# A change to a kernel

A Trainium2 kernel in raw Bass. Each change is traced through the code before it is run; then its result is given, and at the end why.

## The inputs

From the reference program:

~~~python
kernel_name = 'mk_adaln_ffn_d1_seqx_r2_412dc3'
~~~

The reference program's inputs, by name, type and shape:

~~~text
x: float32 [32, 128, 512]
itok_B_0_63: int32 [32]
L0_cond_W: float32 [64, 512, 512]
L0_cond_b: float32 [64, 512]
L0_ffn_w_gate: float32 [1536, 512]
L0_ffn_w_up: float32 [1536, 512]
L0_ffn_w_down: float32 [512, 1536]
~~~

## The kernel

This version passes the check below. Parts that the changes do not touch are left out, as marked.

~~~python
from contextlib import ExitStack
import concourse.bass as bass
from concourse import mybir
B, S, H = 32, 128, 512
CATS = 64
INNER = 1536
BLOCK = 32
P = 128
CHUNK = 512
CHUNKS = B * S // CHUNK
BPC = CHUNK // S
KH = H // P
NT = INNER // P
ROW = NT * CHUNK
PIECE_TILES = 3
PIECE = PIECE_TILES * CHUNK
Q = NT // PIECE_TILES
PIECES = Q * CHUNKS
WCOLS = INNER * H // P
WBLOCKS = WCOLS // BLOCK
TILE_BLOCKS = 512 // BLOCK
SLICES = 3
WSLICES = WCOLS // 512
BANKS = 6
PASS1 = (6, 5, 6, 5, 6, 6, 0, 0)
LEAD = 8
RING = 4
SPILLED = 19
KEPT = PIECES - SPILLED
AHEAD = 6
# ... lines 31 to 36 stand in the diff
ROUND = 1.5 * 2.0 ** 23
ROUND32 = ROUND * 32
RMAX = bass.bass_isa.ReduceOp.max
def adaln_ffn(nc, x, cats, cond_w, cond_b, w_gate, w_up, w_down, out):
    f32, f16, i16 = mybir.dt.float32, mybir.dt.float16, mybir.dt.int16
    i32, u16, bf16 = mybir.dt.int32, mybir.dt.uint16, mybir.dt.bfloat16
    ALU, ACT, AX = mybir.AluOpType, mybir.ActivationFunctionType, mybir.AxisListType
# ... lines 44 to 47 left out
    with ctx:
        arena = ctx.enter_context(nc.sbuf_tensor("arena", [P, 207 * 1024], mybir.dt.uint8))
        base = nc.sbuf_base - 207 * 1024
        def place(name, offset, shape, dt):
            return nc.alloc_sbuf_tensor_at(name, [P] + shape, dt, offset=base + offset)
        K = 1024
        wt_gate = place("wt_gate", 0, [2, KH, INNER], f16)
        prod_ring = place("prod_ring", 0, [RING, PIECE], f32)
        prod_kept = place("prod_kept", 24 * K, [KEPT - 2 * RING, PIECE], f32)
        cond_head = place("cond_head", 24 * K, [CHUNKS - 1, KH, CHUNK], f32)
        xq_head = place("xq_head", 24 * K, [CHUNKS - 1, 2, KH, CHUNK], f16)
        bias_rows = place("bias_rows", 80 * K, [H], f32)
# ... lines 60 to 65 stand in the diff
        act_codes = place("act_codes", 0, [PIECES, PIECE], i16)
        wt_up = place("wt_up", 96 * K, [2, KH, INNER], f16)
        wt_down = place("wt_down", 120 * K, [2, NT, H], f16)
        w_ring = place("w_ring", 96 * K, [BPC, KH, H], f32)
        x_ring = place("x_ring", 128 * K, [BPC, H], f32)
# ... lines 71 to 78 stand in the diff
        back_ring = place("back_ring", R, [AHEAD, PIECE], f32)
        cond_last = place("cond_last", R + 48 * K, [1, KH, CHUNK], f32)
        xq_last = place("xq_last", R + 48 * K, [1, 2, KH, CHUNK], f16)
        up_ring = place("up_ring", R, [AHEAD, PIECE], f32)
        umag = place("umag", 96 * K, [MSLOTS, PIECE], i16)
        junk = place("junk", 108 * K, [2, PIECE], bf16)
        o_even = place("o_even", 96 * K, [Q, 2, PIECE_TILES, CHUNK], f16)
        o_odd_head = place("o_odd_head", R + 44 * K, [Q // 2, 2, PIECE_TILES, CHUNK], f16)
        o_odd_tail = place("o_odd_tail", 0, [Q // 2, 2, PIECE_TILES, CHUNK], f16)
        gate_odd = place("gate_odd", R, [PIECE], f32)
        ocode = place("ocode", R + 6 * K, [2, PIECE], i16)
# ... lines 90 to 93 left out
        C = R + 56 * K
        wstep = place("wstep", C, [3, WBLOCKS], f32)
        wrecip = place("wrecip", C + 2304, [3, WBLOCKS], f32)
        ident32 = place("ident32", C + 4608, [P], f32)
        ident16 = place("ident16", C + 5120, [P], f16)
# ... lines 99 to 107 stand in the diff
        NS = 48
        scal = place("scal", C + 6816, [NS], f32)
        cat_id = place("cat_id", C + 7008, [B], i32)
        assert C + 7136 <= 207 * K
        def cond_chunk_at(i):
            last = isinstance(i, int) and i == CHUNKS - 1
            return cond_last[:, 0:1, :, :] if last else cond_head[:, bass.ds(i, 1), :, :]
        def xq_at(i, part):
            last = isinstance(i, int) and i == CHUNKS - 1
            return xq_last[:, 0:1, part, :, :] if last else xq_head[:, bass.ds(i, 1), part, :, :]
        def act_piece(n):
            return act_codes[:, bass.ds(n, 1), :].rearrange("p a n -> p (a n)")
        def gate_piece(j):
            return (j + LEAD) % PIECES
        def product_at(j):
            if j >= PIECES - RING:
# ... lines 124 to 151 left out
        psum = [ctx.enter_context(nc.psum_tensor(f"bank{n}", [P, CHUNK], f32)) for n in range(6)]
        wt_bank = ctx.enter_context(nc.psum_tensor("wt_bank", [P, 2, KH, P], f16))
        bias_bank = ctx.enter_context(nc.psum_tensor("bias_bank", [P, 512], f32))
        def down_bank(h, r):
            if h == 0:
                return psum[r][:, :]
            if r < 2:
                return psum[BPC + r][:, :]
# ... lines 160 to 182 stand in the diff
        gate_in = [sem(f"gate_in{n}") for n in range(RING)]
        code_made, sig_made, sigq_made = sem("code_made"), sem("sig_made"), sem("sigq_made")
        neg_made, mag_vector, mag_scalar = sem("neg_made"), sem("mag_vector"), sem("mag_scalar")
        product_made = sem("product_made")
        product_out = [sem(f"product_out{n}") for n in range(RING)]
        back_in = [sem(f"back_in{n}") for n in range(AHEAD)]
        act_made = sem("act_made")
        up_in = [sem(f"up_in{n}") for n in range(AHEAD)]
        umag_made, max_used = sem("umag_made"), sem("max_used")
        up_again_in = [sem(f"up_again_in{n}") for n in range(2)]
        gate_again_in = [sem(f"gate_again_in{n}") for n in range(2)]
        sgn_made, signed_made = sem("sgn_made"), sem("signed_made")
        ucode_made, prod_used = sem("ucode_made"), sem("prod_used")
        ocode_made, ohigh_made, o_ready = sem("ocode_made"), sem("ohigh_made"), sem("o_ready")
        xres_in = [sem(f"xres_in{n}") for n in range(2)]
        y_out_done = [sem(f"y_out_done{n}") for n in range(2)]
        ky_made = sem("ky_made")
        out_done, y_made, piece_used = sem("out_done"), sem("y_made"), sem("piece_used")
        third_coded, third_high, third_ready = sem("third_coded"), sem("third_high"), sem("third_ready")
        part_max, all_max = sem("part_max"), sem("all_max")
        scalar_step, scale_ready = sem("scalar_step"), sem("scale_ready")
# ... lines 204 to 206 left out
        w_mul = [scalar_column() for _ in range(3)]
        w_div = [scalar_column() for _ in range(3)]
        s_x, k_x = scalar_column(), scalar_column()
# ... lines 210 to 227 left out
        def _(sp):
            def load_x_batch(i, r, first):
# ... lines 230 to 234 left out
                sp.dma_start(x_ring[:, r, :],
                             x_flat[bass.ds(b, 1), :, :].rearrange("a s d -> (a s) d")).then_inc(x_in[r], 16)
            def load_w_batch(i, r, first):
# ... lines 238 to 240 left out
                if not first:
                    sp.wait_ge(cond_done, b - BPC + 1)
# ... lines 243 to 252 left out
            def load_chunk(i, gate_part):
                for r in range(BPC):
                    load_x_batch(i, r, False)
                    load_w_batch(i, r, False)
                    if gate_part is not None and r % 2 == 1:
                        at = SLICES * (gate_part + r // 2)
                        sp.dma_start(wf[:, at:at + SLICES, :], wg_view[:, at:at + SLICES, :]).then_inc(wgate_in, 16)
            load_chunk(1, 0)
# ... lines 261 to 274 stand in the diff
                n = gate_piece(j)
                sp.wait_ge(stage_out[n % Q % 2], stored(n, 0))
                sp.dma_start(gate_ring[:, j % RING, :], piece_rows(gate_dram, n)).then_inc(gate_in[j % RING], 16)
# ... lines 278 to 284 stand in the diff
                sp.wait_ge(code_made, j + 1)
                load_gate(j + RING)
                if 1 <= j <= SPILLED:
# ... lines 288 to 326 left out
            def finish_chunk(i, pairs_left, last):
                for r in range(BPC):
                    if r < pairs_left:
                        used = held(sp, Q * i + 2 * Q + r + 2)
                        sp.wait_ge(idx_in, 16)
                        sp.wait_ge(ucode_made, used)
                        sp.wait_ge(sgn_made, used)
# ... lines 334 to 341 left out
            with sp.Fori(0, CHUNKS - 3) as i:
                finish_chunk(i, BPC, False)
            finish_chunk(CHUNKS - 3, 1, False)
            finish_chunk(CHUNKS - 2, 0, False)
            finish_chunk(CHUNKS - 1, 0, True)
            for r in range(2):
# ... lines 348 to 360 stand in the diff
            for which in range(PROD + 1):
                over_partitions(which)
        @block.scalar
        def _(act):
            act.dma_start(cat_row[0:CATS, :], cats.rearrange("(a n) -> a n", a=1).to_broadcast([CATS, B]))\
                .then_inc(bias_in, 16)
            act.dma_start(bias_rows[0:CATS, :], cond_b).then_inc(bias_in, 16)
            def copy_xt(i, r, first):
                b = BPC * i + r
                act.wait_ge(x_turned, b + 1)
                if not first or r >= 2:
# ... lines 372 to 410 stand in the diff
                if n % PIECE_TILES == 0 and (not first or q >= 2):
                    act.wait_ge(stage_out[q % 2], done)
                    act.wait_ge(piece_maxed, Q * i + q - 1)
                act.wait_ge(tile_done, t + 1)
                nc.scalar.activation(stage[:, q % 2, n % PIECE_TILES, :], psum[n % BANKS][:, :], ACT.Copy)\
                    .then_inc(tile_copied, 1)
                if n % PIECE_TILES == PIECE_TILES - 1:
                    act.wait_ge(tile_copied, t + 1)
                    act.dma_start(piece_rows(dram, Q * i + q - side * PIECES),
# ... lines 420 to 437 stand in the diff
            for i in range(1, 4):
                gate_chunk(i, False, 1, False)
            gate_chunk(4, False, 2, True)
# ... lines 441 to 456 left out
            def code_magnitude(j):
# ... lines 458 to 460 left out
                nc.scalar.activation(cmag[:, j % 2, :], code[:, j % 2, :], ACT.Abs).then_inc(mag_scalar, 1)
            j = 0
            for c in range(CHUNKS):
                for n in range(NT):
                    copy_tile(CHUNKS + c, n, False, up_dram, 1)
# ... lines 466 to 472 stand in the diff
                        sigmoid(j)
                        if mag_by_act(j):
                            code_magnitude(j)
                        j += 1
            assert j == PIECES
            def up_magnitude(k):
                if k < 2:
                    src = stage[:, k, :, :].rearrange("p t c -> p (t c)")
                else:
                    act.wait_ge(up_in[up_slot(k - 2)], 16 * ((k - 2) // AHEAD) + 16)
                    src = up_ring[:, up_slot(k - 2), :]
                if k >= MSLOTS:
                    act.wait_ge(max_used, k - MSLOTS + 1)
                nc.scalar.activation(umag[:, k % MSLOTS, :], src, ACT.Abs, scale=k_u).then_inc(umag_made, 1)
# ... lines 487 to 489 left out
            def up_codes(i, first):
                for q in range(Q):
# ... lines 492 to 499 left out
                    nc.scalar.activation(ocode[:, q % 2, :], up_again(q), ACT.Copy, scale=k_u)\
                        .then_inc(ucode_made, 1)
            act.wait_ge(umag_made, PIECES)
            up_codes(0, True)
            with act.Fori(1, CHUNKS) as i:
# ... lines 505 to 511 stand in the diff
                if not first or r >= 2:
                    pe.wait_ge(x_copied, b - 1)
                for k in range(KH):
# ... lines 515 to 538 stand in the diff
                mm = nc.tensor.matmul(bias_bank[:, m * B:(m + 1) * B], bias_rows[0:CATS, m * P:(m + 1) * P],
                                      onehot[0:CATS, :], start=True, stop=True)
            mm.then_inc(bias_summed, 1)
            cond_chunk(0, True, False)
            with pe.Fori(1, CHUNKS - 1) as i:
                cond_chunk(i, False, False)
            cond_chunk(CHUNKS - 1, False, True)
            def tile_matmul(i, c, n, wt, first):
# ... lines 547 to 549 left out
                bank = psum[n % BANKS]
                for k in range(KH):
# ... lines 552 to 556 left out
                    nc.tensor.matmul(bank[:, :], w_hi, x_lo, start=False, stop=False)
                    mm = nc.tensor.matmul(bank[:, :], w_lo, x_hi, start=False, stop=(k == KH - 1))
                mm.then_inc(tile_done, 1)
            def gate_chunk(i):
                first = isinstance(i, int) and i == 0
# ... lines 562 to 576 stand in the diff
            for n in range(NT):
                tile_matmul(2 * CHUNKS - 1, CHUNKS - 1, n, wt_up, False)
            def down_tile(h, q, r, t):
                k, bank = PIECE_TILES * q + t, down_bank(h, r)
                o_hi, o_lo = (o_slot(h, q)[:, part, t, r * P:(r + 1) * P] for part in range(2))
# ... lines 582 to 584 left out
            def first_piece():
                for t in range(PIECE_TILES):
# ... lines 587 to 590 left out
                    for r in range(BPC):
                        mm = down_tile(0, 0, r, t)
                mm.then_inc(piece_used, 1)
            def down_quarter(i, h, q, first):
                pe.wait_ge(o_ready, Q * i + q + 1)
                for r in range(BPC):
                    if q == 0 and not first:
                        pe.wait_ge(y_made, BPC * (i - 2) + r + 1)
                    for t in range(PIECE_TILES):
                        mm = down_tile(h, q, r, t)
                    if q == Q - 1:
                        mm.then_inc(out_done, 1)
# ... lines 603 to 609 stand in the diff
                    if h == 0 and q == 0:
                        first_piece()
                    else:
# ... lines 613 to 618 left out
        def _(dve):
            steps = [0]
            def link(ins):
                steps[0] += 1
# ... lines 623 to 630 stand in the diff
                            ALU.is_equal).then_inc(onehot_made, 1)
            def weight_steps(w, which):
                link(V.tensor_scalar(wstep[:, w, :], wstep[:, w, :], 1.0 / W_QMAX, TINY, ALU.mult, ALU.max))
                link(V.reciprocal(wrecip[:, w, :], wstep[:, w, :]))
                V.tensor_reduce(pm[which], wstep[:, w, :], AX.X, ALU.max).then_inc(part_max, 1)
            def weight_scale(w, which):
# ... lines 637 to 640 left out
                link(V.tensor_scalar(tmp[2].bitcast(i32), e_i, -1.0, 268.0, ALU.mult, ALU.add))
                link(V.tensor_scalar(mul_i, tmp[2].bitcast(i32), 23, None, ALU.logical_shift_left))
                link(V.tensor_scalar(tmp[2].bitcast(i32), e_i, 14.0, None, ALU.subtract))
                steps[0] += 1
# ... lines 645 to 667 stand in the diff
                V.tensor_tensor(cond_chunk_at(i)[:, :, :, r * S:(r + 1) * S].rearrange("p a k s -> p (a k) s"),
# ... lines 669 to 680 stand in the diff
                dve.wait_ge(cond_copied, BPC * i + BPC)
                V.tensor_reduce(cond_max[:, bass.ds(i, 1)],
                                cond_chunk_at(i).rearrange("p a k s -> p (a k s)"),
# ... lines 684 to 690 stand in the diff
                V.tensor_reduce(wstep[:, 0, m * part:(m + 1) * part],
                                wf[:, SLICES * m:SLICES * (m + 1), :].rearrange("p n (g e) -> p (n g) e", e=BLOCK),
                                AX.X, ALU.max, apply_absolute_value=True).then_inc(wblocks_maxed, 1)
            def after_chunk_3(r):
                if r == 0:
                    gate_blocks(3)
                if r == 1:
                    dve.wait_ge(wblocks_maxed, KH)
# ... lines 699 to 728 stand in the diff
                count = KH + i if k is None else k + 1
                high, low = (xq_at(i, h)[:, :, ks, :].rearrange("p a k s -> p (a k s)") for h in range(2))
                V.tensor_scalar(high, code, ROUND32, ROUND32, ALU.add, ALU.subtract).then_inc(xhigh_made, 1)
                dve.wait_ge(xhigh_made, count)
                V.tensor_tensor(low, code, high, ALU.subtract).then_inc(xq_ready, 1)
                dve.wait_ge(xq_ready, count)
            def x_codes(i):
                whole = cond_chunk_at(i).rearrange("p a k s -> p (a k s)")
                V.tensor_scalar(xcode[:, :], whole, k_x, None, ALU.mult).then_inc(xcode_made, 1)
                dve.wait_ge(xcode_made, i + 1)
                split_codes(i)
            def piece_max(i, q, side):
                dve.wait_ge(tile_copied, NT * (CHUNKS * side + i) + PIECE_TILES * (q + 1))
                V.tensor_reduce(tile_max[:, side, bass.ds(Q * i + q, 1)], stage[:, q % 2, :, :].rearrange("p t c -> p (t c)"),
                                AX.X, ALU.max, apply_absolute_value=True).then_inc(piece_maxed, 1)
# ... lines 744 to 750 left out
            def down_blocks(i):
                dve.wait_ge(wdown_tile_in, 16 * i + 16)
                V.tensor_reduce(wstep[:, 2, bass.ds(i * (WBLOCKS // KH), WBLOCKS // KH)],
                                wd_tile[:, :].rearrange("p (g e) -> p g e", e=BLOCK),
                                AX.X, ALU.max, apply_absolute_value=True).then_inc(wdown_maxed, 1)
            def gate_chunk(i, w):
                it = i if w == 1 else i - 4
                last = isinstance(i, int) and i == CHUNKS - 1
                if not last:
# ... lines 760 to 767 stand in the diff
                        piece_max(i, q, 0)
                if w == 1:
                    down_blocks(i)
            def late_chunk(i, w, which):
                piece_max(i, 0, 0)
                weight_steps(w, which)
# ... lines 774 to 794 stand in the diff
            dve.wait_ge(wup_in, 16)
            link(V.tensor_reduce(wstep[:, 1, :], wf[:, :, :].rearrange("p n (g e) -> p (n g) e", e=BLOCK),
                                 AX.X, ALU.max, apply_absolute_value=True))
# ... lines 798 to 809 left out
            def step_from_max(which, values, unit, step, factor, meanwhile=None):
                V.tensor_reduce(pm[which], values, AX.X, ALU.max).then_inc(part_max, 1)
# ... lines 812 to 817 left out
                V.tensor_scalar(factor, tmp[1], unit, None, ALU.mult).then_inc(scale_ready, 1)
# ... lines 819 to 824 left out
            V.tensor_copy(tmp[1], s_x).then_inc(scale_ready, 1)
            step_from_max(GATE, tile_max[:, 0, :], tmp[2], s_g, k_g)
            def code_magnitude(j):
# ... lines 828 to 830 left out
                V.tensor_scalar(cmag[:, j % 2, :], code[:, j % 2, :], -1.0, None, ALU.mult).then_inc(neg_made, 1)
                dve.wait_ge(neg_made, mags_to(j))
                V.tensor_tensor(cmag[:, j % 2, :], code[:, j % 2, :], cmag[:, j % 2, :], ALU.max).then_inc(mag_vector, 1)
            def max_step(j):
# ... lines 835 to 845 left out
                if SPILLED + RING <= j < PIECES - RING:
                    at = j - SPILLED - RING
                    dve.wait_ge(tile_done, NT * (CHUNKS + -(-(6 * at + 6) // 8)))
                V.tensor_tensor_reduce(product_at(j), cmag[:, j % 2, :], sigq[:, :], 1.0, 0.0, ALU.mult, ALU.max,
                                       p_max[:, j:j + 1]).then_inc(product_made, 1)
            def act_step(m):
                n = gate_piece((SPILLED + m) % PIECES)
                used = -(-(3 * (n + 1) - 24) // 8)
                if used > 0 and 3 * n < 80:
                    dve.wait_ge(tile_done, NT * (CHUNKS + min(used, CHUNKS - 1)))
                if m >= RING:
                    dve.wait_ge(act_made, m - 2)
                if m < KEPT:
                    src = product_at(SPILLED + m)
                else:
                    k = m - KEPT
                    dve.wait_ge(back_in[back_slot(k)], 16 * (k // AHEAD) + 16)
                    src = back_ring[:, back_slot(k), :]
                V.tensor_scalar(act_piece(n), src, k_p, None, ALU.mult).then_inc(act_made, 1)
# ... lines 865 to 894 left out
            def product_max(k):
# ... lines 896 to 898 left out
                V.tensor_tensor_reduce(junk[:, k % 2, :], act_piece(max_piece(k)), umag[:, k % MSLOTS, :], 1.0, 0.0,
                                       ALU.mult, ALU.max, o_max[:, k:k + 1]).then_inc(max_used, 1)
# ... lines 901 to 904 left out
            def signed_up(i, q):
                dve.wait_ge(ucode_made, Q * i + q + 1)
                dve.wait_ge(sgn_made, Q * i + q + 1)
                V.tensor_tensor(ocode[:, q % 2, :], ocode[:, q % 2, :], sgn[:, q % 2, :], ALU.mult).then_inc(signed_made, 1)
            step_from_max(PROD, o_max[:, :], c_o, s_o, k_o, lambda: signed_up(0, 0))
            dve.wait_ge(scale_ready, R_PROD)
            def first_codes():
                dve.wait_ge(signed_made, 1)
                for t in range(PIECE_TILES):
                    cols, last = slice(t * CHUNK, (t + 1) * CHUNK), t == PIECE_TILES - 1
                    high, low = (o_slot(0, 0)[:, part, t, :] for part in range(2))
                    V.scalar_tensor_tensor(out=ocode[:, 0, cols], in0=act_codes[:, 0, cols], scalar=k_o,
                                           in1=ocode[:, 0, cols], op0=ALU.mult, op1=ALU.mult)\
                        .then_inc(prod_used if last else third_coded, 1)
                    dve.wait_ge(prod_used if last else third_coded, 1 if last else t + 1)
                    V.tensor_scalar(high, ocode[:, 0, cols], ROUND32, ROUND32, ALU.add, ALU.subtract)\
                        .then_inc(ohigh_made if last else third_high, 1)
                    dve.wait_ge(ohigh_made if last else third_high, 1 if last else t + 1)
                    V.tensor_tensor(low, ocode[:, 0, cols], high, ALU.subtract)\
                        .then_inc(o_ready if last else third_ready, 1)
                signed_up(0, 1)
                V.tensor_scalar(k_y, s_o, w_div[2], None, ALU.mult).then_inc(ky_made, 1)
            def product_codes(i, q, h, first, last=False):
                n = Q * i + q
                high, low = (o_slot(h, q)[:, part, :, :].rearrange("p t c -> p (t c)") for part in range(2))
# ... lines 930 to 990 left out
~~~

## The check

Each version is built for the chip and then run in the instruction-level simulator with its race detector on. The run must end, and the outputs must be finite and agree with the reference within bounds. A version can fail by a data race, a semaphore race, a deadlock, NaN or inf, wrong values, a read of memory that it has not written, or a refusal by the build. The simulator fills memory that was never written with NaN and refuses most reads of bytes that still belong to an earlier tile.

## Change 1, to the kernel above

~~~diff
--- before.py
+++ after.py
@@ -31,6 +31,7 @@
 PASS2 = {5: (0, 0, 3, 4), 6: (4, 4, 4, 4), 7: (4, 4, 1, 0)}
 MSLOTS = 4
 ACT_MAG = 3
+TURNED = 7
 ACT_QMAX = 32767.0
 W_QMAX = 7.0
 TINY = 1e-12
@@ -60,6 +61,8 @@
         onehot = place("onehot", 82 * K, [B], f32)
         xcode = place("xcode", 84 * K, [KH * CHUNK], i16)
         wd_tile = place("wd_tile", 88 * K, [INNER], f32)
+        ramp = place("ramp", 94 * K, [32], f32)
+        ramp_turned = place("ramp_turned", 94 * K + 128, [32], f32)
         code = place("code", 80 * K, [2, PIECE], i16)
         sigq = place("sigq", 86 * K, [PIECE], u16)
         cmag = place("cmag", 89 * K, [2, PIECE], i16)
@@ -71,8 +74,7 @@
         xt = place("xt", 136 * K, [2, KH, S], f32)
         R = 144 * K
         wf = place("wf", R, [WSLICES, 512], f32)
-        ws = place("ws", R + 24 * K, [SLICES, 512], f32)
-        wparts = place("wparts", R + 30 * K, [SLICES, 2, 512], f16)
+        wparts = place("wparts", R + 24 * K, [WSLICES, 2, 512], f16)
         stage = place("stage", R + 36 * K, [2, PIECE_TILES, CHUNK], f32)
         gate_ring = place("gate_ring", R, [RING, PIECE], f32)
         sig = place("sig", R + 24 * K, [2, PIECE], f32)
@@ -99,9 +101,8 @@
         bias = place("bias", C + 5376, [B, KH], f32)
         cat_f = place("cat_f", C + 5888, [B], f32)
         cat_row = place("cat_row", C + 6016, [B], i32)
-        part_i = place("part_i", C + 6144, [1], i32)
         part_f = place("part_f", C + 6176, [1], f32)
-        cond_max = place("cond_max", C + 6208, [CHUNKS + 1], f32)
+        cond_max = place("cond_max", C + 6208, [CHUNKS + 2], f32)
         tile_max = place("tile_max", C + 6272, [2, PIECES + 1], f32)
         p_max = place("p_max", C + 6560, [PIECES], f32)
         o_max = place("o_max", C + 6688, [PIECES], f32)
@@ -160,23 +161,32 @@
             if r == 2:
                 return wt_bank[:, :, :, :].rearrange("p h k n -> p (h k n)").bitcast(f32)
             return bias_bank[:, :]
+        TURN_BANKS = (wt_bank, bias_bank, psum[5], psum[4], psum[3], psum[2])
+        def turn_bank(n):
+            bank = TURN_BANKS[n if n < len(TURN_BANKS) else n % 2]
+            if bank is wt_bank:
+                return wt_bank[:, :, :, :]
+            return bank[:, :].bitcast(f16).rearrange("p (h k n) -> p h k n", h=2, k=KH)
         def sem(name):
             return ctx.enter_context(nc.semaphore(name))
         idx_in, bias_in, wgate_in, wup_in = sem("idx_in"), sem("bias_in"), sem("wgate_in"), sem("wup_in")
         w_in = [sem(f"w_in{n}") for n in range(BPC)]
         x_in = [sem(f"x_in{n}") for n in range(BPC)]
-        consts, idents = sem("consts"), sem("idents")
+        ident_made, kx_made = sem("ident_made"), sem("kx_made")
         onehot_made, bias_summed, bias_ready = sem("onehot_made"), sem("bias_summed"), sem("bias_ready")
         x_turned, x_copied = sem("x_turned"), sem("x_copied")
         cond_done, cond_copied = sem("cond_done"), sem("cond_copied")
+        last_half_done, last_half_copied = sem("last_half_done"), sem("last_half_copied")
         w_scaled, w_rounded, w_stepped = sem("w_scaled"), sem("w_rounded"), sem("w_stepped")
         w_high, w_low = sem("w_high"), sem("w_low")
+        w_turned, w_copied = sem("w_turned"), sem("w_copied")
         wt_ready = [sem(f"wt_ready{n}") for n in range(SLICES)]
         wscale_ready = sem("wscale_ready")
         wblocks_maxed = sem("wblocks_maxed")
         wdown_tile_in, wdown_maxed = sem("wdown_tile_in"), sem("wdown_maxed")
         wdown_in = [sem(f"wdown_in{m}") for m in range(KH)]
         xcode_made, xhigh_made, xq_ready = sem("xcode_made"), sem("xhigh_made"), sem("xq_ready")
+        xcode_scalar = sem("xcode_scalar")
         tile_done, tile_copied, piece_maxed = sem("tile_done"), sem("tile_copied"), sem("piece_maxed")
         part_maxed = sem("part_maxed")
         stage_out = [sem(f"stage_out{n}") for n in range(2)]
@@ -261,14 +271,14 @@
             load_chunk(2, 2)
             with sp.Fori(3, CHUNKS) as i:
                 load_chunk(i, None)
-            sp.wait_ge(w_stepped, WSLICES)
+            sp.wait_ge(w_low, WSLICES)
             sp.dma_start(wf[:, :, :], wu_view).then_inc(wup_in, 16)
             with sp.Fori(0, KH) as m:
                 sp.wait_ge(idx_in, 16)
                 sp.wait_ge(wdown_maxed, m + 1)
                 sp.dma_start(wd_tile[:, :], wd_view[:, bass.ds(m, 1), :].rearrange("p a i -> p (a i)"))\
                     .then_inc(wdown_tile_in, 16)
-            sp.wait_ge(w_stepped, 2 * WSLICES)
+            sp.wait_ge(w_low, 2 * WSLICES)
             for m in range(KH):
                 sp.dma_start(wf_down[:, m, :], wd_view[:, m, :]).then_inc(wdown_in[m], 16)
             def load_gate(j):
@@ -278,7 +288,7 @@
             def store_product(j):
                 sp.wait_ge(product_made, j + 1)
                 sp.dma_start(piece_rows(prod_dram, j), prod_ring[:, j % RING, :]).then_inc(product_out[j % RING], 16)
-            sp.wait_ge(w_scaled, 3 * WSLICES)
+            sp.wait_ge(w_low, 3 * WSLICES)
             for j in range(RING):
                 load_gate(j)
             for j in range(PIECES - RING):
@@ -348,13 +358,6 @@
                 sp.wait_ge(y_out_done[r], 16 * B // 2)
         @block.gpsimd
         def _(pool):
-            nc.gpsimd.iota(part_i[:, :], pattern=[[0, 1]], base=0, channel_multiplier=1).then_inc(consts, 1)
-            nc.gpsimd.memset(ident32[:, :], 0.0).then_inc(idents, 1)
-            nc.gpsimd.memset(ident16[:, :], 0.0).then_inc(idents, 1)
-            pool.wait_ge(idents, 2)
-            for ident in (ident32, ident16):
-                nc.gpsimd.affine_select(out=ident[:, :], in_=ident[:, :], compare_op=ALU.not_equal, fill=1.0,
-                                        base=0, pattern=[[-1, P]], channel_multiplier=1).then_inc(idents, 1)
             def over_partitions(which):
                 pool.wait_ge(part_max, which + 1)
                 nc.gpsimd.partition_all_reduce(am[which], pm[which], P, RMAX).then_inc(all_max, 1)
@@ -372,39 +375,49 @@
                     act.wait_ge(cond_done, b - 1)
                 nc.scalar.activation(xt[:, r % 2, :, :], psum[4 + r % 2][:, :].rearrange("p (k s) -> p k s", k=KH),
                                      ACT.Copy).then_inc(x_copied, 1)
-            def high_part(w, it, j, first):
-                n = WSLICES * w + SLICES * it + j
-                act.wait_ge(w_stepped, n + 1)
-                if not first:
-                    act.wait_ge(wt_ready[j], 32 * (KH * w + it))
-                nc.scalar.activation(wparts[:, j, 0, :], ws[:, j, :], ACT.Copy, scale=w_mul[w])\
-                    .then_inc(w_high, 1)
+            def high_part(w, n, slot, used):
+                act.wait_ge(w_stepped, WSLICES * w + n + 1)
+                if used:
+                    act.wait_ge(wt_ready[slot], used)
+                nc.scalar.activation(wparts[:, bass.ds(slot, 1), 0, :].rearrange("p a c -> p (a c)"),
+                                     wf[:, bass.ds(n, 1), :].rearrange("p a c -> p (a c)"),
+                                     ACT.Copy, scale=w_mul[w]).then_inc(w_high, 1)
+            def copy_wt(n):
+                act.wait_ge(w_turned, n + 1)
+                nc.scalar.activation(wt_gate[:, :, :, n * P:(n + 1) * P], turn_bank(n), ACT.Copy).then_inc(w_copied, 1)
             def turn_wt(w, it, j):
                 n = WSLICES * w + SLICES * it + j
                 act.wait_ge(w_low, n + 1)
                 for h in range(2):
-                    if w < 2:
-                        dst = (wt_gate, wt_up)[w][:, h, :, bass.ds((SLICES * it + j) * P, P)]
+                    if w == 1:
+                        dst = wt_up[:, h, :, bass.ds((SLICES * it + j) * P, P)]
                     else:
                         dst = wt_down[:, h, 4 * j:4 * j + 4, bass.ds(it * P, P)]
                     act.dma_start(dst, wparts[:, j, h, :], transpose=True).then_inc(wt_ready[j], 16)
-            def cond_chunk(i, first, weights, first_slice=False):
+            def cond_chunk(i, first, weights=None):
                 for r in range(BPC):
                     copy_xt(i, r, first)
-                    if weights and r == 0 and not first_slice:
-                        turn_wt(0, i - 5, SLICES - 1)
-                    if weights and r >= 1:
-                        high_part(0, i - 4, r - 1, first_slice)
-                    if weights and r >= 2:
-                        turn_wt(0, i - 4, r - 2)
-            cond_chunk(0, True, False)
+                    if weights is not None and r >= weights:
+                        high_part(0, BPC * (i - 4) + r - 1, BPC * (i - 4) + r - 1, 0)
+            cond_chunk(0, True)
             with act.Fori(1, 4) as i:
-                cond_chunk(i, False, False)
+                cond_chunk(i, False)
             act.wait_ge(wscale_ready, 1)
-            cond_chunk(4, False, True, True)
-            for i in range(5, CHUNKS):
-                cond_chunk(i, False, True)
-            turn_wt(0, KH - 1, SLICES - 1)
+            cond_chunk(4, False, 1)
+            with act.Fori(5, CHUNKS - 1) as i:
+                cond_chunk(i, False, 0)
+            for r in range(BPC):
+                copy_xt(CHUNKS - 1, r, False)
+                if r == 0:
+                    high_part(0, WSLICES - 1, WSLICES - 1, 0)
+            for n in range(2):
+                copy_wt(n)
+            act.wait_ge(kx_made, 1)
+            for k in range(1, KH):
+                nc.scalar.activation(xcode[:, k * CHUNK:(k + 1) * CHUNK], cond_head[:, 0, k, :], ACT.Copy, scale=k_x)\
+                    .then_inc(xcode_scalar, 1)
+            for n in range(2, TURNED):
+                copy_wt(n)
             def copy_tile(i, n, first, dram, side):
                 q, t = n // PIECE_TILES, NT * i + n
                 done = 16 * (Q // 2) * i + 16 * (q // 2)
@@ -420,18 +433,21 @@
                                   stage[:, q % 2, :, :].rearrange("p t c -> p (t c)")).then_inc(stage_out[q % 2], 16)
             def gate_chunk(i, first, w, late):
                 it = i if w == 1 else i - 4
+                used = 32 * (KH * (w - 1) + it)
                 for n in range(NT):
                     copy_tile(i, n, first, gate_dram, 0)
+                    if first and n < WSLICES - TURNED:
+                        copy_wt(TURNED + n)
                     if late:
                         if n == 7:
                             act.wait_ge(wscale_ready, w + 1)
                         if 7 <= n < 7 + SLICES:
-                            high_part(w, it, n - 7, False)
+                            high_part(w, n - 7, n - 7, used)
                         if n >= NT - SLICES:
                             turn_wt(w, it, n - NT + SLICES)
                     else:
                         if n % 4 == 1:
-                            high_part(w, it, n // 4, False)
+                            high_part(w, SLICES * it + n // 4, n // 4, used)
                         if n % 4 == 3:
                             turn_wt(w, it, n // 4)
             gate_chunk(0, True, 1, True)
@@ -466,7 +482,7 @@
                     if j < PIECES and due(PASS1[c], n, NT):
                         if j == 0:
                             for w_slot in range(SLICES):
-                                act.wait_ge(wt_ready[w_slot], 96 * KH)
+                                act.wait_ge(wt_ready[w_slot], 64 * KH)
                             gate_code(0)
                         if j + 1 < PIECES:
                             gate_code(j + 1)
@@ -505,7 +521,7 @@
                 up_codes(i, False)
         @block.tensor
         def _(pe):
-            pe.wait_ge(idents, 4)
+            pe.wait_ge(ident_made, 1)
             def turn_x(i, r, first):
                 b = BPC * i + r
                 pe.wait_ge(x_in[r], 16 * i + 16)
@@ -515,24 +531,43 @@
                     mm = nc.tensor.transpose(psum[4 + r % 2][:, k * S:(k + 1) * S],
                                              x_ring[:, r, k * P:(k + 1) * P], ident32[:, :])
                 mm.then_inc(x_turned, 1)
-            def cond_matmul(i, r, first):
+            def cond_matmul(i, r, first, last=False):
                 b = BPC * i + r
                 pe.wait_ge(x_copied, b + 1)
                 pe.wait_ge(w_in[r], 16 * i + 16)
                 if not first:
                     pe.wait_ge(cond_copied, b - BPC + 1)
+                if last:
+                    pe.wait_ge(cond_copied, B - BPC + 1)
                 for m in range(KH):
+                    bank = psum[0] if last and m < KH // 2 else psum[r]
                     for k in range(KH):
-                        mm = nc.tensor.matmul(psum[r][:, m * S:(m + 1) * S], w_ring[:, r, k, m * P:(m + 1) * P],
+                        mm = nc.tensor.matmul(bank[:, m * S:(m + 1) * S], w_ring[:, r, k, m * P:(m + 1) * P],
                                               xt[:, r % 2, k, :], start=(k == 0), stop=(k == KH - 1))
+                    if last and m == KH // 2 - 1:
+                        mm.then_inc(last_half_done, 1)
                 mm.then_inc(cond_done, 1)
+            def turn_w(n):
+                pe.wait_ge(w_low, n + 1)
+                if n >= len(TURN_BANKS):
+                    pe.wait_ge(w_copied, n - 5 if n < len(TURN_BANKS) + 2 else n - 1)
+                elif TURN_BANKS[n] is psum[3]:
+                    pe.wait_ge(cond_copied, B)
+                elif TURN_BANKS[n] is psum[2]:
+                    pe.wait_ge(cond_copied, B - 1)
+                elif TURN_BANKS[n] is psum[4] or TURN_BANKS[n] is psum[5]:
+                    pe.wait_ge(x_copied, B)
+                for h in range(2):
+                    for k in range(KH):
+                        mm = nc.tensor.transpose(turn_bank(n)[:, h, k, :], wparts[:, n, h, k * P:(k + 1) * P], ident16[:, :])
+                mm.then_inc(w_turned, 1)
             def cond_chunk(i, first, last):
                 for r in range(BPC):
                     if r < BPC - 1:
                         turn_x(i, r + 1, first)
                     elif not last:
                         turn_x(i + 1, 0, False)
-                    cond_matmul(i, r, first)
+                    cond_matmul(i, r, first, last and r == BPC - 1)
             turn_x(0, 0, True)
             pe.wait_ge(onehot_made, 1)
             for m in range(KH):
@@ -562,15 +597,20 @@
                 if not first:
                     pe.wait_ge(xq_ready, KH + i)
                 for n in range(NT):
+                    if first:
+                        pe.wait_ge(w_copied, max(n + 1, 6 - 2 * (n - 2) if n == 2 else 0))
                     tile_matmul(i, i, n, wt_gate, first)
-            for j in range(SLICES):
-                pe.wait_ge(wt_ready[j], 32 * KH)
+                    if first and n < WSLICES - TURNED:
+                        turn_w(TURNED + n)
+            pe.wait_ge(ident_made, 2)
+            for n in range(TURNED):
+                turn_w(n)
             gate_chunk(0)
             with pe.Fori(1, CHUNKS - 1) as i:
                 gate_chunk(i)
             gate_chunk(CHUNKS - 1)
             for j in range(SLICES):
-                pe.wait_ge(wt_ready[j], 64 * KH)
+                pe.wait_ge(wt_ready[j], 32 * KH)
             with pe.Fori(0, CHUNKS - 1) as i:
                 for n in range(NT):
                     tile_matmul(CHUNKS + i, i, n, wt_up, False)
@@ -603,7 +643,7 @@
                 if q < Q - 1:
                     mm.then_inc(piece_used, 1)
             for j in range(SLICES):
-                pe.wait_ge(wt_ready[j], 96 * KH)
+                pe.wait_ge(wt_ready[j], 64 * KH)
             pe.wait_ge(tile_copied, 2 * NT * CHUNKS)
             for h in range(2):
                 for q in range(Q):
@@ -623,8 +663,22 @@
                 ins.then_inc(scalar_step, 1)
                 dve.wait_ge(scalar_step, steps[0])
             V = nc.vector
-            dve.wait_ge(consts, 1)
-            link(V.tensor_copy(part_f[:, :], part_i[:, :]))
+            link(V.memset(ramp[:, 0:1], 0.0))
+            link(V.memset(ident32[:, :], 0.0))
+            for n in (1, 2, 4, 8, 16):
+                link(V.tensor_scalar(ramp[:, n:2 * n], ramp[:, 0:n], float(n), None, ALU.add))
+            link(V.transpose(ramp_turned[:, :], ramp[:, :]))
+            for g in range(P // 32):
+                mine = slice(32 * g, 32 * g + 32)
+                done = V.tensor_scalar(ident32[mine, mine], ramp[mine, :], ramp_turned[mine, 0:1], None, ALU.is_equal)
+                if g < P // 32 - 1:
+                    link(done)
+            done.then_inc(ident_made, 1)
+            dve.wait_ge(ident_made, 1)
+            for g in range(CATS // 32):
+                mine = slice(32 * g, 32 * g + 32)
+                link(V.tensor_scalar(part_f[mine, :], ramp_turned[mine, 0:1], 32.0 * g, None, ALU.add))
+            V.tensor_copy(ident16[:, :], ident32[:, :]).then_inc(ident_made, 1)
             dve.wait_ge(bias_in, 32)
             link(V.tensor_copy(cat_f[0:CATS, :], cat_row[0:CATS, :]))
             V.tensor_scalar(onehot[0:CATS, :], cat_f[0:CATS, :], part_f[0:CATS, 0:1], None,
@@ -645,23 +699,23 @@
                 V.tensor_scalar(div_i, tmp[2].bitcast(i32), 23, None, ALU.logical_shift_left).then_inc(scalar_step, 1)
                 dve.wait_ge(scalar_step, steps[0])
                 V.tensor_copy(tmp[0], am[which]).then_inc(wscale_ready, 1)
-            def blocks(a, w, it, j):
-                at = (SLICES * it + j) * TILE_BLOCKS
-                return a[:, w, bass.ds(at, TILE_BLOCKS)].unsqueeze(2).to_broadcast([P, TILE_BLOCKS, BLOCK])
-            def quantise_slice(w, it, j):
-                n = WSLICES * w + SLICES * it + j
-                src = wf[:, bass.ds(SLICES * it + j, 1), :].rearrange("p a (g e) -> p (a g) e", e=BLOCK)
-                dst = ws[:, j, :].rearrange("p (g e) -> p g e", e=BLOCK)
-                V.tensor_tensor(dst, src, blocks(wrecip, w, it, j), ALU.mult).then_inc(w_scaled, 1)
-                dve.wait_ge(w_scaled, n + 1)
-                V.tensor_scalar(ws[:, j, :], ws[:, j, :], ROUND, ROUND, ALU.add, ALU.subtract).then_inc(w_rounded, 1)
-                dve.wait_ge(w_rounded, n + 1)
-                V.tensor_tensor(dst, dst, blocks(wstep, w, it, j), ALU.mult).then_inc(w_stepped, 1)
-            def low_part(w, it, j):
-                n = WSLICES * w + SLICES * it + j
-                dve.wait_ge(w_high, n + 1)
-                V.scalar_tensor_tensor(out=wparts[:, j, 1, :], in0=ws[:, j, :], scalar=w_mul[w], in1=wparts[:, j, 0, :],
-                                       op0=ALU.mult, op1=ALU.subtract).then_inc(w_low, 1)
+            def blocks(a, w, n):
+                return a[:, w, bass.ds(n * TILE_BLOCKS, TILE_BLOCKS)].unsqueeze(2).to_broadcast([P, TILE_BLOCKS, BLOCK])
+            def quantise_slice(w, n):
+                count = WSLICES * w + n + 1
+                flat = wf[:, bass.ds(n, 1), :].rearrange("p a c -> p (a c)")
+                by_block = wf[:, bass.ds(n, 1), :].rearrange("p a (g e) -> p (a g) e", e=BLOCK)
+                V.tensor_tensor(by_block, by_block, blocks(wrecip, w, n), ALU.mult).then_inc(w_scaled, 1)
+                dve.wait_ge(w_scaled, count)
+                V.tensor_scalar(flat, flat, ROUND, ROUND, ALU.add, ALU.subtract).then_inc(w_rounded, 1)
+                dve.wait_ge(w_rounded, count)
+                V.tensor_tensor(by_block, by_block, blocks(wstep, w, n), ALU.mult).then_inc(w_stepped, 1)
+            def low_part(w, n, slot):
+                dve.wait_ge(w_high, WSLICES * w + n + 1)
+                dve.wait_ge(w_stepped, WSLICES * w + n + 1)
+                high, low = (wparts[:, bass.ds(slot, 1), h, :].rearrange("p a c -> p (a c)") for h in range(2))
+                V.scalar_tensor_tensor(out=low, in0=wf[:, bass.ds(n, 1), :].rearrange("p a c -> p (a c)"),
+                                       scalar=w_mul[w], in1=high, op0=ALU.mult, op1=ALU.subtract).then_inc(w_low, 1)
             def add_bias(i, r):
                 b = BPC * i + r
                 dve.wait_ge(cond_done, b + 1)
@@ -669,12 +723,13 @@
                                 psum[r][:, :].rearrange("p (k s) -> p k s", k=KH),
                                 bias[:, bass.ds(b, 1), :].rearrange("p a k -> p (a k)").unsqueeze(2).to_broadcast([P, KH, S]),
                                 ALU.add).then_inc(cond_copied, 1)
-            def cond_chunk(i, weights, between=None):
+            def cond_chunk(i, weights=None, between=None):
                 for r in range(BPC):
-                    if weights and r < SLICES:
-                        quantise_slice(0, i - 4, r)
-                    if weights and r >= 1:
-                        low_part(0, i - 4, r - 1)
+                    if weights is not None:
+                        n = BPC * (i - 4) + r
+                        quantise_slice(0, n)
+                        if r >= weights:
+                            low_part(0, n - 2, n - 2)
                     add_bias(i, r)
                     if between:
                         between(r)
@@ -684,7 +739,7 @@
                                 AX.X, ALU.max, apply_absolute_value=True)
             dve.wait_ge(bias_summed, 1)
             link(V.tensor_copy(bias[:, :, :], bias_bank[:, 0:KH * B].rearrange("p (k b) -> p b k", k=KH)))
-            cond_chunk(0, False)
+            cond_chunk(0)
             def gate_blocks(m):
                 dve.wait_ge(wgate_in, 16 * m + 16)
                 part = WBLOCKS // KH
@@ -699,30 +754,42 @@
                     weight_steps(0, WG)
                 if r == 3:
                     weight_scale(0, WG)
-            cond_chunk(1, False, lambda r: gate_blocks(0) if r == 3 else None)
-            cond_chunk(2, False, lambda r: gate_blocks(r // 2 + 1) if r % 2 == 1 else None)
-            cond_chunk(3, False, after_chunk_3)
-            with dve.Fori(4, CHUNKS - 1) as i:
-                cond_chunk(i, True)
-            def last_max(r):
-                if r >= BPC - 2:
-                    dve.wait_ge(cond_copied, B - BPC + r + 1)
-                    old = (BPC - 1) * S
-                    cols = slice(0, old) if r == BPC - 2 else slice(old, CHUNK)
-                    at = CHUNKS - 1 if r == BPC - 2 else CHUNKS
-                    link(V.tensor_reduce(cond_max[:, at:at + 1], cond_last[:, 0, :, cols], AX.XY, ALU.max,
-                                         apply_absolute_value=True))
-            for r in range(BPC):
-                if r < SLICES:
-                    quantise_slice(0, CHUNKS - 5, r)
-                if r >= 1:
-                    low_part(0, CHUNKS - 5, r - 1)
+            cond_chunk(1, None, lambda r: gate_blocks(0) if r == 3 else None)
+            cond_chunk(2, None, lambda r: gate_blocks(r // 2 + 1) if r % 2 == 1 else None)
+            cond_chunk(3, None, after_chunk_3)
+            cond_chunk(4, 2)
+            with dve.Fori(5, CHUNKS - 1) as i:
+                cond_chunk(i, 0)
+            def last_max(at, cols, ks=slice(0, KH)):
+                link(V.tensor_reduce(cond_max[:, at:at + 1], cond_last[:, 0, ks, cols], AX.XY, ALU.max,
+                                     apply_absolute_value=True))
+            old = (BPC - 1) * S
+            for r in range(BPC - 1):
+                if r < 2:
+                    low_part(0, WSLICES - 2 + r, WSLICES - 2 + r)
                 add_bias(CHUNKS - 1, r)
-                last_max(r)
+            dve.wait_ge(cond_copied, B - 1)
+            last_max(CHUNKS - 1, slice(0, old))
+            for half in range(2):
+                ks = slice(half * KH // 2, (half + 1) * KH // 2)
+                if half == 0:
+                    dve.wait_ge(last_half_done, 1)
+                else:
+                    dve.wait_ge(cond_done, B)
+                V.tensor_tensor(cond_last[:, 0, ks, old:CHUNK],
+                                psum[half * (BPC - 1)][:, ks.start * S:ks.stop * S].rearrange("p (k s) -> p k s", s=S),
+                                bias[:, B - 1, ks].unsqueeze(2).to_broadcast([P, KH // 2, S]),
+                                ALU.add).then_inc(cond_copied if half else last_half_copied, 1)
+                if half == 0:
+                    dve.wait_ge(last_half_copied, 1)
+                else:
+                    dve.wait_ge(cond_copied, B)
+                last_max(CHUNKS + half, slice(old, CHUNK), ks)
             V.tensor_reduce(pm[COND], cond_max[:, :], AX.X, ALU.max).then_inc(part_max, 1)
             dve.wait_ge(all_max, COND + 1)
             link(V.tensor_scalar(s_x, am[COND], 1.0 / ACT_QMAX, TINY, ALU.mult, ALU.max))
-            link(V.reciprocal(k_x, s_x))
+            V.reciprocal(k_x, s_x).then_inc(kx_made, 1)
+            dve.wait_ge(kx_made, 1)
             def split_codes(i, k=None):
                 ks = slice(0, KH) if k is None else slice(k, k + 1)
                 code = xcode[:, ks.start * CHUNK:ks.stop * CHUNK]
@@ -760,8 +827,8 @@
                     x_codes(i + 1)
                 for q in range(Q):
                     if q < SLICES:
-                        quantise_slice(w, it, q)
-                        low_part(w, it, q)
+                        quantise_slice(w, SLICES * it + q)
+                        low_part(w, SLICES * it + q, q)
                     if last and q == Q - 1:
                         last_piece_max(0)
                     else:
@@ -774,21 +841,22 @@
                 weight_scale(w, which)
                 if w == 2:
                     dve.wait_ge(wdown_in[KH - 1], 16)
-                quantise_slice(w, 0, 0)
+                quantise_slice(w, 0)
                 piece_max(i, 1, 0)
-                quantise_slice(w, 0, 1)
-                quantise_slice(w, 0, 2)
+                quantise_slice(w, 1)
+                quantise_slice(w, 2)
                 low_part(w, 0, 0)
                 piece_max(i, 2, 0)
-                low_part(w, 0, 1)
-                low_part(w, 0, 2)
+                low_part(w, 1, 1)
+                low_part(w, 2, 2)
                 piece_max(i, 3, 0)
                 if w == 1:
                     down_blocks(i)
-            V.tensor_scalar(xcode[:, :], cond_head[:, 0, :, :].rearrange("p k s -> p (k s)"), k_x, None, ALU.mult)\
-                .then_inc(xcode_made, 1)
+            V.tensor_scalar(xcode[:, 0:CHUNK], cond_head[:, 0, 0, :], k_x, None, ALU.mult).then_inc(xcode_made, 1)
             dve.wait_ge(xcode_made, 1)
             for k in range(KH):
+                if k:
+                    dve.wait_ge(xcode_scalar, k)
                 split_codes(0, k)
             V.tensor_copy(tmp[0], s_x).then_inc(wdown_maxed, 1)
             x_codes(1)
~~~

### Trace

1. The diff, hunk by hunk.
   - `TURNED = 7` is new.
   - `ramp` and `ramp_turned` are placed at 94K.
   - `ws` is gone, and `wparts` becomes [12, 2, 512] f16 at R+24K.
   - `part_i` is gone, and `cond_max` has 10 columns.
   - `turn_bank` covers six PSUM banks. New semaphores are `ident_made`, `kx_made`, `last_half_*`, `w_turned`, `w_copied` and `xcode_scalar`.
   - SP reload gates wait on `w_low`. The Pool constants are removed.
   - ACT: `high_part` reads `wf`, `copy_wt` evacuates turns, and ACT makes `xcode` for k = 1..3. `wt_ready` counts drop by one weight.
   - PE: the last cond matmul is split over psum[0] and psum[3], and `turn_w` is added.
   - DVE: identities are built from the ramp, `wf` is quantised in place, the schedule of `low_part` changes, the last max is split, and chunk 0 `xcode` covers only k = 0.

2. Constants: CHUNKS 8, BPC 4, KH 4, NT 12, WSLICES 12, PIECES 32, Q 4.

3. Does the identity come out right? `ramp` doubles from column 0 to 31, with each step linked. The 32×32 block transpose gives `ramp_turned[p,0]` = p mod 32. Each diagonal block then compares column with p mod 32, all operands starting in the same quadrant. The first three blocks are linked and the fourth raises `ident_made` to 1. `part_f` gets p for p < 64, and `ident16` raises `ident_made` to 2, which PE awaits before `turn_w`. The bytes 94K..94K+256 lie past `wd_tile` (88K+6K) and below 96K. This closes.

4. Are weight slices produced and consumed consistently? DVE quantises n = 0..3 in chunk 4, 4..7 in chunk 5 and 8..11 in chunk 6. Its `low_part` runs 0,1, then 2..5, then 6..9, then 10 and 11. ACT `high_part` runs 0,1,2, then 3..6, 7..10, and 11 in the last chunk at r = 0. At chunk 5, r = 0, DVE needs high 2, issued by ACT at chunk 4, r = 3. The last, low 11 at r = 1, needs high 11 at r = 0. No cycle. SP reloads `wf` at `w_low` 12, 24 and 36, after both readers.

5. Does `stage` collide with the longer `wparts`? `wparts` slot 6 starts at R+36K, where `stage` starts. Tile n (n < 6) writes the bytes of slot 6+n. `copy_tile(n)` waits `tile_done` n+1, and PE issues `turn_w(6+n)` before tile n. The Trainium skill (TensorE page) states that matmuls complete in program order, so slot 6 is read before tile 0, and slot 11 (`turn_w(11)`, after tile 4) before tile 5. Closed by `tile_done`.

6. Turn banks. n = 0 and 1 use `wt_bank` and `bias_bank`; n = 2..5 use psum[5], [4], [3], [2], guarded by `x_copied` 32, `cond_copied` 32 and 31. n = 6 waits `w_copied` 1, n = 7 waits 2, n = 8 waits 7, and n = 11 waits 10: each is the previous user of its bank. Tile 2 waits for 6, which frees psum[2] through psum[5]. ACT issues `copy_wt(7+n)` after `copy_tile(n)`, so the waits can all be met.

7. The split last cond matmul: first half in psum[0] columns 0:256, waiting `cond_copied` 29, which is the reader of batch 28. Second half in psum[3] columns 256:512, with the `cond_copied` 28 wait. DVE reads `psum[half * 3]` at the matching columns, after `last_half_done` 1 and `cond_done` 32. Columns 7, 8 and 9 of `cond_max` are written and 0..6 come from the chunks. 10 × 4 = 40 B from C+6208 ends at C+6248, below `tile_max`.

8. Transposing DMAs: weight 1 slot reuse waits 32·it, and weight 2 starts at 128. The final total is 2 weights × 4 × 2 × 16 = 256 = 64·KH. The counts agree.

9. Chunk 0 codes. ACT, after `kx_made` 1, runs `activation(xcode[:, k * CHUNK:...], cond_head[:, 0, k, :], ..., scale=k_x)` for k = 1, 2, 3. The destination columns are disjoint from DVE's k = 0, and DVE waits `xcode_scalar` k before it reads them. That orders `xcode` itself. Is the source, `cond_head`, safe while ACT reads it?

10. `cond_head` and `xq_head` both start at 24K. In chunk 0, `cond_head` k occupies bytes 2K·k to 2K·(k+1). `xq_head` chunk 0 has high k at 1K·k and low k at 4K + 1K·k. Each chunk is 8K in both views, so they alias exactly.

11. DVE runs `V.tensor_scalar(xcode[:, 0:CHUNK], ...)`, waits `xcode_made` 1 (its own), then `split_codes(0, 0)` with no `xcode_scalar` wait, since `if k:` is false. It writes high at bytes 0..1K, which only DVE itself read. Then `V.tensor_tensor(low, ...)` writes bytes 4K..5K, the first 256 fp32 columns of `cond_head[:, 0, 2, :]`. ACT reads exactly these bytes in its k = 2 activation.

12. Could another wait order them? Between `kx_made` and this low write, DVE waits only `kx_made`, `xcode_made` and `xhigh_made`, all raised by DVE. ACT's k = 2 read waits only for earlier DVE work, and it follows `copy_wt(0)`, `copy_wt(1)` and the k = 1 activation. At k = 1, DVE waits `xcode_scalar` 1, which proves only ACT's k = 1 read, then writes low at 5K..6K, again inside the k = 2 source. At k = 2, waiting for 2, low goes to 6K..7K, the k = 3 source, which ACT has not shown to be finished. In the old text one DVE instruction read the whole chunk, with `xcode_made` awaited before any split; the share moved to ACT lost that cover.

13. Weighing: the weight pipeline, banks, counts and identities close. The chunk 0 overlay leaves DVE writes unordered against ACT reads on every schedule, before any gate tile. Overwritten fp32 could also yield bad codes, but the unordered pair is met first. The forecast is a data race on the bytes shared by `xq_head` and `cond_head` chunk 0.

Verdict before the run: it fails with a data race (chance of passing: 4 in 100).

### Result

The version failed with a data race.

~~~text
RaceCondition: Single-core race (core 0)
WRITE(xq_head_53) without proper synchronization with prior op READ(cond_head_52) which is Activation instruction #50, but this WRITE is only synchronized with Activation instructions through #46.
Prior Instruction I-1161 : ACT Activation out=[dt.int16@xcode_56_set+1024:[[2048, 128], [1, 512]]] in=[dt.float32@cond_head_52_set+1024:[[14336, 128], [1, 512]], 0, dt.float32@scal_101_set+23:[[48, 128], [1, 1]], 0] func=ActivationFunctionType.Copy  update:S[xcode_scalar]++1
Current Instruction I-4897 : DVE TensorTensor wait:S[xhigh_made]>=1 out=[dt.float16@xq_head_53_set+2048:[[28672, 128], [1, 512]]] in=[dt.int16@xcode_56_set:[[2048, 128], [1, 512]], dt.float16@xq_head_53_set:[[28672, 128], [1, 512]]] op=AluOpType.subtract  update:S[xq_ready]++1
~~~

## Trying a fix

Steps 9 to 12 found this fault: READ(cond_head_52) at +1024 is ACT's k = 2 activation (I-1161, Activation #50), and the unordered WRITE(xq_head_53) at +2048 is DVE's low write of `split_codes(0, 0)` (I-4897). A repair needs `xcode_scalar` 2 before the first two splits, then 3.

~~~diff
--- before.py
+++ after.py
@@ -856,6 +856,5 @@
             dve.wait_ge(xcode_made, 1)
             for k in range(KH):
-                if k:
-                    dve.wait_ge(xcode_scalar, k)
+                dve.wait_ge(xcode_scalar, 2 if k < KH // 2 else KH - 1)
                 split_codes(0, k)
             V.tensor_copy(tmp[0], s_x).then_inc(wdown_maxed, 1)
~~~

Low writes for k = 0 and 1 lie in source 2, now read; those for k = 2 and 3 lie in source 3, read at count 3. High writes touch only sources 0 and 1, also read. Every count still covers the `xcode` columns of its split. ACT reaches all three increments after `w_turned` 2 and `kx_made`, which need none of these splits, so no deadlock follows. What remains is a second fault that the early stop hid. Chance of passing: 86 in 100.

The patched version passed the check.

The run confirms that the reported race is gone and that no second fault follows in the simulator; the patched version was not run on a chip. The patch cures the fault: all of ACT's work on k = 1..3 stays. It orders somewhat more than it must, since the high writes for k = 0, 1 and 2 now wait for one or two increments more than their own bytes and codes need. Keeping the change's waits and adding the stronger one inside `split_codes`, between `high` and `low`, would hold back further only the low writes and, behind the low write for k = 0 in DVE's program order, the high write for k = 1.

## Why change 1 failed

The deciding rule, that accesses by two engines to the same bytes, at least one of them a write, need to be ordered through semaphores, comes from the Trainium skill's architecture page. Before the change, one DVE instruction read the whole chunk and its own signal was awaited before any split. A chip would be exposed too: its engines run independently, and a low write landing before ACT's read turns fp32 inputs into f16 pairs. The damage itself was not run.

The trace in hindsight. The forecast was right, and steps 10 to 12 decided it. The message names only the first of the unordered pairs that steps 11 and 12 list.

One detail of step 4 is wrong: at `w_low` 36 SP does not reload `wf` but runs `load_gate`, which fills `gate_ring` in the same bytes at R; the wait is needed all the same.

That detail aside, the patched version's pass agrees with steps 3 to 8 under the simulator; part of the body of `tile_matmul` is left out, so for those lines step 6's claim that the waits can all be met rests on that pass alone.

To carry over. When part of an in-place conversion moves to a second engine, map each output slice to bytes of the overlaid source, and check that every write is ordered after the other engine's read of those bytes, not merely after the making of the operand it consumes.
